# Score tiles run twelve steps ahead instead of sixteen, with the max-row transfers, job table, gate schedule and sync-queue order refitted

A Trainium2 kernel in raw Bass, reviewed for correctness before it was run.

## The reference

~~~python
import numpy as np
import jax
import jax.numpy as jnp
def _softmax(x, axis=-1):
    return jax.nn.softmax(x, axis=axis)
def _gelu(x):
    return jax.nn.gelu(x, approximate=True)
def _silu(x):
    return jax.nn.silu(x)
def _sigmoid(x):
    return jax.nn.sigmoid(x)
def _layernorm(x, axis=-1, eps=1e-05):
    m = jnp.mean(x, axis=axis, keepdims=True)
    v = jnp.var(x, axis=axis, keepdims=True)
    return (x - m) / jnp.sqrt(v + eps)
def _scatter_add(tgt, idx, src, axis=0):
    return tgt.at[idx].add(src)
def _segment_sum(src, seg, n):
    return jax.ops.segment_sum(src, seg, n)
kernel_name = 'mk_flamingo_gated_d1_seqx_r4_651f52'
def setup_inputs(seed: int=0):
    np.random.seed(seed)
    _w = jnp.asarray
    def _rec_inputs():
        import jax
        import jax.numpy as jnp
        _rk = jax.random.key(seed)
        x = 7.22e-05 + 1 * jax.random.normal(jax.random.fold_in(_rk, 1), (8, 256, 512), jnp.float32)
        _lenS = 256 - jax.random.randint(jax.random.fold_in(_rk, 7), (8,), 0, max(1, 256 // 4) + 1, jnp.int32)
        _lenS2 = 256 - jax.random.randint(jax.random.fold_in(_rk, 8), (8,), 0, max(1, 256 // 4) + 1, jnp.int32)
        _ctx_2048P = jax.random.normal(jax.random.fold_in(_rk, 11), (8, 16, 512), jnp.float32)
        _ctx_2048c = jax.random.dirichlet(jax.random.fold_in(_rk, 511), 0.3 * jnp.ones((16,), jnp.float32), (8, 256))
        _ctx_2048t = jnp.einsum('bsk,bkd->bsd', _ctx_2048c, _ctx_2048P)
        _ctx_2048t = _ctx_2048t * jax.lax.rsqrt(jnp.mean(jnp.square(_ctx_2048t)) + 1e-12) * 0.953939
        ctx_2048 = 4.13588e-05 + 0.999923 * (_ctx_2048t + 0.3 * jax.random.normal(jax.random.fold_in(_rk, 611), (8, 256, 512), jnp.float32))
        _g = jax.random.normal(jax.random.fold_in(_rk, 9001), (2, 1), jnp.float32)
        _g = jnp.sign(_g) * jnp.maximum(jnp.abs(_g), 1.0) + (_g == 0) * 1.0
        g_xattn = _g[0]
        g_ffn = _g[1]
        return (x, ctx_2048, g_xattn, g_ffn)
    x, ctx_2048, g_xattn, g_ffn = _rec_inputs()
    def _L0_xattn_setup():
        import jax, jax.numpy as jnp
        import numpy as np
        B, D, N, H = (4, 256, 512, 16)
        HD = D // H
        def rotate_half(x):
            x1 = x[..., 0::2]
            x2 = x[..., 1::2]
            return jnp.stack((-x2, x1), axis=-1).reshape(x.shape)
        def apply_cached_rotary_emb(freqs, t):
            return t * freqs[0] + rotate_half(t) * freqs[1]
        key = jax.random.key(seed)
        ks = jax.random.split(key, 13)
        s = 1.0 / np.sqrt(D)
        inp = {'query': jax.random.normal(ks[0], (B, D, N), jnp.float32), 'key': jax.random.normal(ks[1], (B, D, N), jnp.float32), 'value': jax.random.normal(ks[2], (B, D, N), jnp.float32), 'encoding': jax.random.normal(ks[3], (2, 1, 1, N, HD), jnp.float32), 'Wq': jax.random.normal(ks[4], (D, D), jnp.float32) * s, 'bq': jax.random.normal(ks[5], (D,), jnp.float32) * s, 'Wk': jax.random.normal(ks[6], (D, D), jnp.float32) * s, 'bk': jax.random.normal(ks[7], (D,), jnp.float32) * s, 'Wv': jax.random.normal(ks[8], (D, D), jnp.float32) * s, 'bv': jax.random.normal(ks[9], (D,), jnp.float32) * s, 'Wm': jax.random.normal(ks[10], (D, D), jnp.float32) * s, 'bm': jax.random.normal(ks[11], (D,), jnp.float32) * s}
        return inp
    _L0_xattn_all = _L0_xattn_setup()
    _L0_xattn_in = {k: v for k, v in _L0_xattn_all.items() if k in ('encoding', 'Wq', 'bq', 'Wk', 'bk', 'Wv', 'bv', 'Wm', 'bm')}
    del _L0_xattn_all
    def _L0_ffn_setup():
        import jax, jax.numpy as jnp
        import numpy as np
        B, S, D, M, E, K = (4, 512, 512, 1024, 8, 2)
        def _routed_moe(x, gate_w, w0, w1, wo):
            T = x.shape[0]
            logits = jnp.einsum('td,de->te', x, gate_w)
            top_logits, top_idx = jax.lax.top_k(logits, K)
            top_w = jax.nn.softmax(top_logits, axis=-1)
            cw = jnp.zeros((T, E), dtype=x.dtype).at[jnp.arange(T)[:, None], top_idx].add(top_w)
            out = jnp.zeros_like(x)
            for e in range(E):
                h = jax.nn.silu(x @ w0[e]) * (x @ w1[e])
                out = out + cw[:, e:e + 1] * (h @ wo[e])
            return out
        key = jax.random.key(seed)
        ks = jax.random.split(key, 5)
        inputs = jax.random.normal(ks[0], (B, S, D), dtype=jnp.float32)
        gate_w = jax.random.normal(ks[1], (D, E), dtype=jnp.float32) * D ** (-0.5)
        w0 = jax.random.normal(ks[2], (E, D, M), dtype=jnp.float32) * D ** (-0.5)
        w1 = jax.random.normal(ks[3], (E, D, M), dtype=jnp.float32) * D ** (-0.5)
        wo = jax.random.normal(ks[4], (E, M, D), dtype=jnp.float32) * M ** (-0.5)
        decoder_segment_ids = jax.random.randint(jax.random.fold_in(key, 1), (B, S), 0, 2).astype(jnp.int32)
        decoder_positions = jnp.tile(jnp.arange(S, dtype=jnp.int32)[None, :], (B, 1))
        return {'inputs': inputs, 'gate_w': gate_w, 'w0': w0, 'w1': w1, 'wo': wo, 'decoder_segment_ids': decoder_segment_ids, 'decoder_positions': decoder_positions}
    _L0_ffn_all = _L0_ffn_setup()
    _L0_ffn_in = {k: v for k, v in _L0_ffn_all.items() if k in ('gate_w', 'w0', 'w1', 'wo', 'decoder_segment_ids', 'decoder_positions')}
    del _L0_ffn_all
    return {'x': x, 'ctx_2048': ctx_2048, 'g_xattn': g_xattn, 'g_ffn': g_ffn, 'L0_xattn_encoding': _L0_xattn_in['encoding'], 'L0_xattn_Wq': _L0_xattn_in['Wq'], 'L0_xattn_bq': _L0_xattn_in['bq'], 'L0_xattn_Wk': _L0_xattn_in['Wk'], 'L0_xattn_bk': _L0_xattn_in['bk'], 'L0_xattn_Wv': _L0_xattn_in['Wv'], 'L0_xattn_bv': _L0_xattn_in['bv'], 'L0_xattn_Wm': _L0_xattn_in['Wm'], 'L0_xattn_bm': _L0_xattn_in['bm'], 'L0_ffn_gate_w': _L0_ffn_in['gate_w'], 'L0_ffn_w0': _L0_ffn_in['w0'], 'L0_ffn_w1': _L0_ffn_in['w1'], 'L0_ffn_wo': _L0_ffn_in['wo'], 'L0_ffn_decoder_segment_ids': _L0_ffn_in['decoder_segment_ids'], 'L0_ffn_decoder_positions': _L0_ffn_in['decoder_positions']}
def reference(x, ctx_2048, g_xattn, g_ffn, L0_xattn_encoding, L0_xattn_Wq, L0_xattn_bq, L0_xattn_Wk, L0_xattn_bk, L0_xattn_Wv, L0_xattn_bv, L0_xattn_Wm, L0_xattn_bm, L0_ffn_gate_w, L0_ffn_w0, L0_ffn_w1, L0_ffn_wo, L0_ffn_decoder_segment_ids, L0_ffn_decoder_positions):
    import jax
    import jax.numpy as jnp
    def _L0_xattn_ref(query, key, value, encoding, Wq, bq, Wk, bk, Wv, bv, Wm, bm):
        import jax, jax.numpy as jnp
        import numpy as np
        B, D, N, H = (4, 256, 512, 16)
        HD = D // H
        def rotate_half(x):
            x1 = x[..., 0::2]
            x2 = x[..., 1::2]
            return jnp.stack((-x2, x1), axis=-1).reshape(x.shape)
        def apply_cached_rotary_emb(freqs, t):
            return t * freqs[0] + rotate_half(t) * freqs[1]
        b, d_model, n = query.shape
        def proj(W, bias, x):
            return jnp.einsum('oi,bin->bon', W, x) + bias[None, :, None]
        q = proj(Wq, bq, query).reshape(b, HD, H, n)
        k = proj(Wk, bk, key).reshape(b, HD, H, n)
        v = proj(Wv, bv, value).reshape(b, HD, H, n)
        q = jnp.transpose(apply_cached_rotary_emb(encoding, jnp.transpose(q, (0, 2, 3, 1))), (0, 3, 1, 2))
        k = jnp.transpose(apply_cached_rotary_emb(encoding, jnp.transpose(k, (0, 2, 3, 1))), (0, 3, 1, 2))
        scores = jnp.einsum('bdhn,bdhm->bhnm', q, k) / np.float32(np.sqrt(HD))
        prob = jax.nn.softmax(scores, axis=-1)
        x = jnp.einsum('bhnm,bdhm->bdhn', prob, v)
        out = jnp.einsum('oi,bin->bon', Wm, x.reshape(b, d_model, n)) + bm[None, :, None]
        return out
    def _L0_ffn_ref(inputs, gate_w, w0, w1, wo, decoder_segment_ids, decoder_positions):
        import jax, jax.numpy as jnp
        import numpy as np
        B, S, D, M, E, K = (4, 512, 512, 1024, 8, 2)
        def _routed_moe(x, gate_w, w0, w1, wo):
            T = x.shape[0]
            logits = jnp.einsum('td,de->te', x, gate_w)
            top_logits, top_idx = jax.lax.top_k(logits, K)
            top_w = jax.nn.softmax(top_logits, axis=-1)
            cw = jnp.zeros((T, E), dtype=x.dtype).at[jnp.arange(T)[:, None], top_idx].add(top_w)
            out = jnp.zeros_like(x)
            for e in range(E):
                h = jax.nn.silu(x @ w0[e]) * (x @ w1[e])
                out = out + cw[:, e:e + 1] * (h @ wo[e])
            return out
        b, s, d = inputs.shape
        x = inputs.reshape(b * s, d)
        out = _routed_moe(x, gate_w, w0, w1, wo)
        return out.reshape(b, s, d)
    x = x + jnp.tanh(g_xattn[0]) * _L0_xattn_ref(_layernorm(x, axis=-1), ctx_2048, ctx_2048, L0_xattn_encoding, L0_xattn_Wq, L0_xattn_bq, L0_xattn_Wk, L0_xattn_bk, L0_xattn_Wv, L0_xattn_bv, L0_xattn_Wm, L0_xattn_bm)
    x = x + jnp.tanh(g_ffn[0]) * _L0_ffn_ref(_layernorm(x, axis=-1), L0_ffn_gate_w, L0_ffn_w0, L0_ffn_w1, L0_ffn_wo, L0_ffn_decoder_segment_ids, L0_ffn_decoder_positions)
    return x
_drawn_inputs = setup_inputs
def setup_inputs(seed=0):
    import zlib
    import numpy as np
    out = dict(_drawn_inputs(seed))
    spreads = {}
    factors = {}
    for name, (base, spread) in spreads.items():
        noise = np.random.default_rng([zlib.crc32(name.encode()), seed]).standard_normal(out[name].shape)
        drawn = base * np.exp(spread * noise) if base else spread * noise
        out[name] = jnp.asarray(drawn.astype(out[name].dtype))
    for name, factor in factors.items():
        out[name] = (out[name] * factor).astype(out[name].dtype)
    return out
~~~

## The kernel before

This version passed the check below.

Parts that the change does not touch are left out, as marked.

~~~python
from contextlib import ExitStack
import numpy as np
import concourse.bass as bass
from concourse import mybir
F32 = mybir.dt.float32
I32 = mybir.dt.int32
U32 = mybir.dt.uint32
F16 = mybir.dt.float16
ALU = mybir.AluOpType
ACT = mybir.ActivationFunctionType
AX_X = mybir.AxisListType.X
ENG = mybir.EngineType
NB, D, N, H, HD = 8, 256, 512, 16, 16
NH = 2 * NB
EPS = 1e-5
NE, M = 8, 1024
REG = 2048 + 512
LEAST = 4
MAXT = 56
ROW, NUMBER = 528, 520
FIRST, LAST = -3, 17
class Sems:
    def __init__(self, nc, ctx):
        self.nc, self.ctx, self.by_name = nc, ctx, {}
    def __getitem__(self, name):
        if name not in self.by_name:
            self.by_name[name] = self.ctx.enter_context(self.nc.semaphore(name))
        return self.by_name[name]
class Chain:
    def __init__(self, eng, sem):
        self.eng, self.sem, self.n = eng, sem, 0
    def __call__(self, ins):
        ins.then_inc(self.sem, 1)
        self.n += 1
        self.eng.wait_ge(self.sem, self.n)
    def more(self, ins):
        ins.then_inc(self.sem, 1)
        self.n += 1
    def settle(self):
        self.eng.wait_ge(self.sem, self.n)
def jobs_at(ph, s):
    if ph == -3:
        return [("q", 0), ("k", 0)] if s == 0 else []
    if ph == -2:
        return [("q", 1), ("k", 1)] if s == 0 else []
    if ph == -1:
        return {0: [("q", 2)], 3: [("v", 0)], 6: [("v", 1)], 9: [("m", 0)], 10: [("k", 2)]}.get(s, [])
    a, prev, b = ph + 3, ph - 1, (ph - 3) // 2
    now, before, ahead, routed = 0 <= ph < NH, 0 <= prev < NH, a < NH, ph % 2 and 0 <= b < NB
    valued = ph >= 0 and ph + 2 < NH
    table = {0: [(ahead, "q", a)], 1: [(now, "m", 2 * ph + 1)], 2: [(ahead, "k", a)], 3: [(before, "n", 2 * prev + 1)],
             9: [(0 <= ph + 1 < NH, "m", 2 * ph + 2)]}
    if ph % 2 == 0:
        table |= {4: [(before, "b", prev)], 6: [(before, "o", prev - 1)], 8: [(before, "o", prev)], 12: [(valued, "v", ph + 2), (now, "n", 2 * ph)]}
    else:
        table |= {4: [(routed, "f", 2 * b)], 6: [(routed, "f", 2 * b + 1), (before, "b", prev)], 8: [(routed, "l", b)], 12: [(valued, "v", ph + 2)],
                  13: [(routed, "r", b)], 14: [(now, "n", 2 * ph)]}
    return [(kind, i) for due, kind, i in table.get(s, []) if due]
RING = (0, 2, 1)
SWAPPED = (5, 3)
OWN = {("k", 0): 6, ("o", NH - 1): 0, ("f", NH - 1): 1}
CUT, AHEAD = 6, 3
GATED = (0, 2, 5, 1, 4, 2, 2, 3, 2, 2, 6, 3, 6, 2, 4, 4)
SHARED = (4, 5, 7)
def homes():
    bank, ahead, count, last, held, turn = {}, {}, {}, {}, {b: 0 for b in SHARED}, 0
    def put(user, b):
        bank[user], ahead[user], last[b] = b, last.get(b), user
        if isinstance(user, tuple):
            held[b] += 1
            count[user] = held[b]
    for ph in range(FIRST, LAST + 1):
        for s in range(16):
            users = [32 * ph + 2 * s + j for j in range(2)] if 0 <= ph < NH else []
            for user in users + [j for j in jobs_at(ph, s) if j not in OWN]:
                if 0 <= ph < NH:
                    put(user, SHARED[turn % 3])
                    turn += 1
                else:
                    put(user, 7)
    return bank, ahead, count, held
BANK, IN_BANK, JOBS_TO, JOBS_IN = homes()
class Memory:
    def __init__(self, nc, ctx):
        self.nc, self.ctx = nc, ctx
        sb = self.sb
        self.psum = ctx.enter_context(nc.psum_tensor("psum", [128, 8, 512], F32))
        p = self.psum
        self.psS = [p[:, 0:2, :], p[:, 2:4, :]]
        self.psV = p[:, 6, :]
        self.Xs = nc.dram_tensor("Xs", (NE * REG, ROW), F32, kind="Internal").ap()
        self.far = nc.dram_tensor("far", (128,), F32, kind="Internal").ap()
        self.scr = nc.dram_tensor("scr", (2, 2, 2, 128, 512), F16, kind="Internal").ap()
# ... lines 94 to 118 left out
        flat = self.stg[:, :, :].rearrange("p r n -> p (r n)")
        stk = flat[:, 0:6144].bitcast(F16).rearrange("p (r w h n) -> p r w h n", r=3, w=2, h=4)
        self.stk = [stk[:, RING[r]] for r in range(3)]
        early = flat[:, 6144:12288].rearrange("p (b t n) -> p b t n", b=6, t=2)
        self.cx = [early[:, (b + 2) % 6] for b in range(6)] + [v[:, 1, i] for i in range(2)]
        self.Pb = self.wh[(0, 2)][:, :, :].rearrange("p a n -> p (a n)").bitcast(F32).rearrange("p (a h n) -> p a h n", a=2, h=4)
    def home(self, user):
        return self.psum[:, OWN[user] if user in OWN else BANK[user], :]
    def sb(self, name, shape, dt=F32):
        return self.ctx.enter_context(self.nc.sbuf_tensor(name, shape, dt))
    def attention(self):
# ... lines 130 to 147 left out
        self.bq, self.bv, self.bm, self.gx = sb("bq", [128, 2, 2]), sb("bv", [128, 2]), sb("bm", [128, 2]), sb("gx", [128, 1])
        self.fx, self.swap = sb("fx", [128, 2, 64]), sb("swap", [128, 128])
        self.big, self.bigs = sb("big", [128, 6 + NB]), sb("bigs", [128, 6 + NB])
        self.farb = sb("farb", [128, 128])
# ... lines 152 to 160 left out
        self.MX, self.m12 = sb("MX", [128, 2, 32]), sb("m12", [128, 2, 16], F16)
        self.mT = sb("mT", [32, 128], F16)
        self.warm = sb("warm", [128, 3])
        self.U, self.rs, self.ON, self.OT = sb("U", [128, 512]), sb("rs", [128, 16]), sb("ON", [128, 4, 128]), sb("OT", [128, 2, 512])
        self.inv, self.before, self.short = sb("inv", [128, 2]), sb("before", [128, 1]), sb("short", [128, 1])
    def experts(self):
        sb = self.sb
# ... lines 168 to 176 left out
def nth(i, of):
    return i // of + 1
def evacuated(eng, S, job):
    if job in OWN:
# ... lines 181 to 185 left out
def tensor_attention(pe, m, S):
    def turn(user):
        held = IN_BANK.get(user)
        if isinstance(held, tuple):
            evacuated(pe, S, held)
# ... lines 191 to 205 left out
    def swap_first(w):
        evacuated(pe, S, ("qk"[w], 0))
        pe.wait_ge(S["rope_in"], 80)
        pe.matmul(m.psum[:, SWAPPED[w], :], m.swap[:, :], m.qb[:, w, :], start=True, stop=True).then_inc(S[f"swapped{w}"], 32)
    def values(i, ccs=(0, 1)):
        b, half = i // 2, i % 2
        bank = m.home(("v", i))
        pe.wait_ge(S[f"ctx{b}"], 16)
        for cc in ccs:
            c = 2 * half + cc
            for it in range(2):
                last = pe.matmul(bank[:, cc * 256:cc * 256 + 256], m.cx[b][:, it, c * 128:c * 128 + 128], m.wT[:, 2, it, :],
                                 start=(it == 0), stop=(it == 1))
        if 1 in ccs:
            last.then_inc(S["valued"], 1)
    def flip_max(i):
        pe.wait_ge(S["max_split"], i + 1)
# ... lines 223 to 274 left out
            last = pe.matmul(bank[:, 16:24], m.ones[:, :], m.CS[:, :], start=True, stop=True)
        if b == NB - 1:
            pe.matmul(bank[:, 16:24], m.ones[:, :], m.CS[:, :], start=True, stop=False)
            for i in range(2):
                last = pe.matmul(bank[:, 16:24], m.ones[:, :], m.SEL[:, i, :], start=False, stop=(i == 1))
        last.then_inc(S["ranked"], 1)
    def job(kind, i):
        turn((kind, i))
        if kind in "qk":
            project("qk".index(kind), i)
        else:
            {"v": values, "m": flip_max, "n": flip_sums, "b": flip_back, "o": project_out, "f": flip_x, "l": logits, "r": rank}[kind](i)
    def score_pair(hb, i):
        p, n0, tile = i // 4, i % 4 * 128, hb * 16 + i
        if tile >= 2:
            pe.wait_ge(S["maxed"], tile - 1)
        for w in range(2):
            pe.wait_ge(S[f"stk{hb % 3}{w}"], 96 * nth(hb, 3))
        for u in (1, 0):
            rows = slice(64 * u, 64 * u + 48)
            last = pe.matmul(m.psS[tile % 2][:, u, :], m.stk[hb % 3][rows, 0, p, n0:n0 + 128], m.stk[hb % 3][rows, 1, p, :],
                             start=True, stop=True, tile_position=(64 * u, 0))
        last.then_inc(S["scored"], 1)
    def flipped_tile(hb, g, c, hh):
        p, u, tile = 2 * g + hh // 2, hh % 2, hb * 32 + g * 16 + c * 4 + hh
        rows = slice(64 * u, 64 * u + 50)
        turn(tile)
        if c == 0 and hh == 0:
            pe.wait_ge(S[f"mrow{hb % 3}"], 64 * (2 * (hb // 3) + g + 1))
            pe.wait_ge(S["const_rows"], 3)
        pe.matmul(m.home(tile), m.stk[hb % 3][rows, 1, p, c * 128:c * 128 + 128], m.stk[hb % 3][rows, 0, p, :],
                  start=True, stop=True, tile_position=(64 * u, 0)).then_inc(S["flip_scored"], 1)
    def weigh(hb, g, c):
        b, t, i = hb // 2, hb % 2, hb * 2 + g
        pe.wait_ge(S["exped"], 4 * (4 * i + c) + 4)
        if c == 0:
            evacuated(pe, S, ("v", 2 * b + 1))
            if i:
                pe.wait_ge(S["U"], i)
            else:
                evacuated(pe, S, ("k", 0))
        for hh in range(4):
            last = pe.matmul(m.psV[32 * hh:32 * hh + 32, :], m.vT[:, b % 2, c, 8 * t + 4 * g + hh, :], m.Pb[:, c % 2, hh, :],
                             start=(c == 0), stop=(c == 3), tile_position=(0, 32 * hh), skip_group_check=True)
        last.then_inc(S["weighed"], 1)
    def early(n, bank=m.psum[:, SHARED[0], :]):
        pe.wait_ge(S["dve_step"], 1)
        if bank is m.psV:
            evacuated(pe, S, ("k", 0))
        for i in range(n):
            pe.matmul(bank, m.zero[:, 0:64].bitcast(F16), m.zero[:, 0:256].bitcast(F16), start=True, stop=True)
    EARLY_IDLE = {("q", 0): 20, ("k", 1): 24}
    def first_gate(lo, hi):
        pe.wait_ge(S["maxed"], 16 * NH)
        pe.wait_ge(S["first_rows"], 16)
        for i in range(lo, hi):
            w, j = i // 24, i // 12 % 2
# ... lines 332 to 336 left out
    def second_gate(lo, hi):
        pe.wait_ge(S["second_rows"], 16)
        for i in range(lo, hi):
            j, w = i // 24, i // 12 % 2
            if i == 0:
                pe.wait_ge(S["exped"], 32 * NH)
                for bank in (4, 5):
                    pe.wait_ge(S[f"bank{bank}_free"], JOBS_IN[bank])
            if i == 24:
                pe.wait_ge(S["hidden"], 2)
            last = gate_part(pe, m, m.xg, w, j, i % 12, (4, 2)[j] + w)
            if w == 1 and i % 12 == 11:
                last.then_inc(S["gated"], 1)
    def first_result(part):
        hp, wp = ((0, 0), (1, 0), (0, 1))[part]
        if part == 0:
            pe.wait_ge(S["U"], 2 * NH)
        if part < 2:
            pe.wait_ge(S[("h_upper_flipped", "h_lower_flipped")[hp]], 16)
        for c in range(8):
            if wp:
                pe.wait_ge(S["lower2"], c // 2 + 1)
            last = pe.matmul(m.psum[:, 6, :], m.hT[:, hp, c, :], m.wh[(0, 2)][:, wp, c * 512:c * 512 + 512],
                             start=(c == 0 and part == 0), stop=(c == 7 and part == 2))
        if part == 2:
            last.then_inc(S["result"], 1)
    ready = None
    for ph in range(FIRST, NH):
        is_t, is_s = 0 <= ph < NH, 0 <= ph + 1 < NH
        if ph == -1:
            early(20)
        for st in range(8):
            g, c = st // 4, st % 4
            for k in range(2):
                if is_t:
                    flipped_tile(ph, g, c, 2 * k)
                if is_s:
                    score_pair(ph + 1, 2 * st + k)
                if is_t:
                    flipped_tile(ph, g, c, 2 * k + 1)
                if k == 1:
                    if ready is not None:
                        weigh(*ready)
                    ready = (ph, g, c) if is_t else None
                s = 2 * st + k
                if ph == -1 and s in (1, 11):
                    project(s // 11, 2, its=(1,))
                if ph == -1 and s in (4, 7):
                    values(s // 7, ccs=(1,))
                if ph == NH - 1 and s:
                    first_gate(sum(GATED[:s]), sum(GATED[:s + 1]))
                if ph == -1 and s in (2, 5, 8, 9, 12, 13, 14, 15):
                    early(3)
                if ph == 0 and s < 3:
                    early(2, m.psV)
                if ph == -2 and s == 0:
                    swap_first(0)
                    swap_first(1)
                for kind, i in jobs_at(ph, s):
                    if (kind, i) in EARLY_IDLE:
                        early(EARLY_IDLE[(kind, i)])
                    if ph == -1 and kind in "qkv":
                        turn((kind, i))
                        if kind == "v":
                            values(i, ccs=(0,))
                        else:
                            project("qk".index(kind), i, its=(0,))
                    else:
                        job(kind, i)
    weigh(*ready)
    second_gate(0, 3)
    job("n", 2 * NH - 1)
    second_gate(3, 7)
    job("b", NH - 1)
    second_gate(7, 13)
    job("o", NH - 2)
    job("o", NH - 1)
    second_gate(13, 38)
    job("f", NH - 2)
    job("f", NH - 1)
# ... lines 417 to 423 left out
def gate_part(pe, m, rows, w, j, i, bank):
    k, xp, wp = i // 3, (0, 0, 1)[i % 3], (0, 1, 0)[i % 3]
    c = k * 1024 + j * 512
    return pe.matmul(m.psum[:, bank, :], rows[:, 4 * xp + k, :], m.wh[(0, w)][:, wp, c:c + 512], start=(i == 0), stop=(i == 11), skip_group_check=True)
def stack(eng, m, S, w, hb, us=(0, 1)):
    eng.wait_ge(S[f"scr{hb % 2}{w}"], 16 * nth(hb, 2))
# ... lines 430 to 432 left out
    for j, part in enumerate((0, 0, 1) if w == 0 else (0, 1, 0)):
        heads = m.scr[hb % 2, w, part].rearrange("(p u d) n -> u d p n", u=2, d=16)
        for u in us:
            r = 64 * u + 16 * j
            eng.dma_start(m.stk[hb % 3][r:r + 16, w, :, :], heads[u]).then_inc(S[f"stk{hb % 3}{w}"], 16)
def load_x(eng, m, S, io, b):
    eng.dma_start(m.xs[:, 2 * b:2 * b + 2, :], io["x"][b].rearrange("(t p) n -> p t n", p=128)).then_inc(S[f"x{b}"], 16)
# ... lines 440 to 454 left out
EARLY = ((0, 0), (1, 0))
def scalar_attention(act, m, S, io):
    def load(dst, name, sem):
        act.dma_start(dst[:], io[name]).then_inc(S[sem], 16)
    def root(call, lo, hi):
        act.wait_ge(S["var"], call)
# ... lines 461 to 484 left out
    def job(kind, i):
# ... lines 486 to 491 left out
        elif kind == "v":
            valued(i)
    def valued(i):
        b, half = i // 2, i % 2
        act.wait_ge(S["valued"], i + 1)
        if b >= 2:
            act.wait_ge(S["weighed"], 8 * (2 * b - 2))
# ... lines 499 to 504 left out
    def exps(hb, g, c, hh):
        tile, group = hb * 32 + g * 16 + c * 4 + hh, hb * 8 + g * 4 + c
        act.wait_ge(S["flip_scored"], tile + 1)
        if hh == 0 and group >= 2:
            act.wait_ge(S["weighed"], group - 1)
        act.activation(m.Pb[:, c % 2, hh, :], m.home(tile), ACT.Exp, scale=m.es[:, hb // 2:hb // 2 + 1]).then_inc(S["exped"], 1)
    def sums(i):
        act.wait_ge(S["weighed"], 4 * i + 4)
# ... lines 513 to 515 left out
    load(m.wT, "wT", "wT")
    for dst, nm in ((m.bq, "bq"), (m.fx, "fx"), (m.fT, "fT"), (m.swap, "swap"), (m.sgn, "sgn")):
        load(dst, nm, "rope_in")
    root(1, 0, 2)
    for dst, nm in ((m.bv, "bv"), (m.bm, "bm"), (m.gx, "gx"), (m.wmT, "wmT")):
        load(dst, nm, "small")
    for dst, nm in ((m.gw, "gw"), (m.gf, "gf"), (m.tri, "tri"), (m.ones, "ones"), (m.io8, "io8"), (m.route, "route"), (m.tok, "tok")):
        load(dst, nm, "router")
    for kind, i in jobs_at(-3, 0):
        job(kind, i)
# ... lines 526 to 538 left out
    for ph in range(-1, NH):
        for st in range(8):
            g, c = st // 4, st % 4
            for k in range(2):
                if 0 <= ph < NH:
                    for j in range(2):
                        exps(ph, g, c, 2 * k + j)
                if k == 1 and st in (0, 4):
                    i = 2 * ph + g - 1
                    if 0 <= i < 2 * NH:
                        sums(i)
                for kind, i in jobs_at(ph, 2 * st + k):
                    job(kind, i)
                s = 2 * st + k
                if ph % 2 and 0 <= (ph - 3) // 2 < NB and s == 8:
                    rows_upper((ph - 3) // 2)
# ... lines 555 to 598 left out
def place(m, e, w):
    return m.stg[:, (2, 1, 2)[w] if e == 0 else w, :]
def upper(act, m, S, e, w, c):
    cols = slice(1024 * c, 1024 * c + 1024)
# ... lines 603 to 629 left out
def scales(dve, step, m, S, e, w):
# ... lines 631 to 637 left out
    if w == 1:
        dve.reciprocal(m.scw[:, v], m.ivw[:, v]).then_inc(S["scales1"], 1)
        return
    step(dve.reciprocal(m.scw[:, v], m.ivw[:, v]))
    if w == 0:
# ... lines 643 to 658 left out
def newton(eng, step, y, ya, ve):
    for i in range(3):
# ... lines 661 to 664 left out
        if i < 2:
            step(last)
    return last
def norm(eng, m, S, b):
    for k in range(2):
# ... lines 670 to 672 left out
def vector_attention(dve, m, S):
# ... lines 674 to 686 left out
    def guess(b):
# ... lines 688 to 692 left out
        step.settle()
        for k in range(2):
            step.more(dve.tensor_scalar(m.vx[:, k:k + 1], m.mv[:, 2 * b + k, 1:2], EPS, None, ALU.add))
        step.settle()
        for k in range(2):
            step.more(dve.tensor_scalar(m.yxi[:, k:k + 1], m.vx[:, k:k + 1].bitcast(I32), 1, None, ALU.arith_shift_right))
        step.settle()
        for k in range(2):
            last = dve.tensor_scalar(m.rstd[:, 2 * b + k:2 * b + k + 1].bitcast(I32), m.yxi[:, k:k + 1], -1.0, float(0x5F3759DF), ALU.mult, ALU.add)
            if k == 0:
                step.more(last)
        last.then_inc(S["x_guess"], 1)
    def reduce_scores(hb, i):
        p, tile = i // 4, hb * 16 + i
        c0 = 16 * (p // 2) + 4 * (p % 2) + i % 4
        dve.wait_ge(S["scored"], tile + 1)
        dve.tensor_reduce(m.MX[:, hb % 2, c0:c0 + 9:8], m.psS[tile % 2], AX_X, ALU.max, negate=True).then_inc(S["maxed"], 1)
    def split_max(i):
        s = m.MX[:, i // 2 % 2, 16 * (i % 2):16 * (i % 2) + 16]
        dve.wait_ge(S["maxed"], 8 * i + 8)
        if i:
            dve.wait_ge(S["max_flipped"], i)
        step(dve.tensor_scalar(m.m12[:, 0, :], s, 2.0 ** -15, None, ALU.mult))
        dve.scalar_tensor_tensor(out=m.m12[:, 1, :], in0=s, scalar=2.0 ** -15, in1=m.m12[:, 0, :], op0=ALU.mult, op1=ALU.subtract).then_inc(S["max_split"], 1)
    def max_flipped(i):
        dve.wait_ge(S["max_flipped"], i + 1)
        if i:
            p = (i - 1) // 2
            dve.wait_ge(S[f"mrow{p % 3}"], 64 * (2 * (p // 3) + (i - 1) % 2 + 1))
        empties(dve.tensor_copy(m.mT[:, :], m.home(("m", i)).bitcast(F16)[0:32, 0:128]), S, ("m", i))
    def sums_flipped(i):
        hb, g = i // 2, i % 2
        dve.wait_ge(S["sums_flipped"], i + 1)
        if hb:
            dve.wait_ge(S["flipped_back"], hb)
        v = m.home(("n", i)).rearrange("p (t g e) -> p t g e", g=4, e=32)
        o = m.ON[:, :, g * 64:g * 64 + 64].rearrange("p t (g d) -> p t g d", d=16)
        step(dve.reciprocal(m.rs[:, :].rearrange("p (t g) -> p t g", g=4), v[:, :, :, 16]))
        rb = m.rs[:, :].rearrange("p (t g o) -> p t g o", g=4, o=1).to_broadcast([128, 4, 4, 16])
        empties(dve.tensor_tensor(o, v[:, :, :, 0:16], rb, ALU.mult), S, ("n", i))
    def out_done(i):
        dve.wait_ge(S["out_done"], i + 1)
        dve.wait_ge(S["biased"], i + 1)
        empties(dve.scalar_tensor_tensor(out=m.xs[:, i, :], in0=m.home(("o", i)), scalar=m.tg[:, 0:1], in1=m.xs[:, i, :],
                                         op0=ALU.mult, op1=ALU.add), S, ("o", i))
    def x1_stats(b, k):
        evacuated(dve, S, ("o", 2 * b + k))
        step.more(dve.bn_stats(m.bst2[:, k, :], m.xs[:, 2 * b + k, :]))
    def x1_guess(b):
        step.settle()
        if b:
            dve.wait_ge(S["x1_root"], b)
        for k in range(2):
            step.more(dve.bn_aggr(m.mv2[:, k, :], m.bst2[:, k, :]))
        step.settle()
        step(dve.tensor_scalar(m.ve[:, :], m.mv2[:, :, 1], EPS, 2.0 ** -20, ALU.add, ALU.mult))
        step(dve.tensor_scalar(m.yi[:, :], m.ve[:, :].bitcast(I32), 1, None, ALU.arith_shift_right))
# ... lines 750 to 812 left out
    def ranked(b):
# ... lines 814 to 816 left out
        if b == CUT:
            step.more(dve.tensor_copy(m.before[:, :], bank[:, 16:17]))
            step(dve.tensor_copy(rk, bank[:, 0:16].rearrange("p (i e) -> p i e", i=2)))
            step(dve.scalar_tensor_tensor(out=m.short[:, :], in0=m.before[:, :], scalar=128.0 * AHEAD, in1=m.before[:, :], op0=ALU.max, op1=ALU.subtract))
            empties(dve.tensor_scalar(rk[:, :, 0], rk[:, :, 0], m.short[:, 0:1], None, ALU.add), S, ("r", b))
            return
        if b == NB - 1:
            dve.tensor_copy(m.total[:, :], bank[:, 16:24]).then_inc(S["totals"], 1)
# ... lines 825 to 921 left out
    def scale(n, by):
# ... lines 923 to 931 left out
        step.more(dve.tensor_scalar(m.sbias[:, n, 0:1], m.bq[:, w, 0:1], m.sc[:, v], None, ALU.mult))
        return dve.tensor_scalar(m.sbias[:, n, 1:2], m.bq[:, w, 1:2], m.sc[:, v], None, ALU.mult)
    def first_scales():
        dve.wait_ge(S["largest_of_all"], 1)
# ... lines 936 to 940 left out
    def ctx_rows(to, b):
        dve.wait_ge(S[f"ctx{b}"], 16)
        return dve.tensor_reduce(to, m.cx[b].rearrange("p t n -> p (t n)"), AX_X, ALU.max, apply_absolute_value=True)
    def k_scale(b):
        if b == 1:
            dve.wait_ge(S["largest_of_all"], 2)
        scale(1 + b, m.bigs[:, 6 + b:7 + b]).then_inc(S["k_scale"], 1)
    dve.memset(m.epst[:, :], EPS).then_inc(S["eps"], 1)
    dve.memset(m.CS[:, :], 0.0).then_inc(S["eps"], 1)
    step(dve.memset(m.zero[:, :], 0.0))
    step.more(dve.memset(m.sums[:, :, 0:8], 0.0))
    step(dve.memset(m.Xr[:, :, :, 512:ROW], 0.0))
    stats(0, 2)
    variances(0, 2)
    dve.wait_ge(S["wT"], 16)
    step.more(dve.tensor_reduce(m.big[:, 0:2], m.wT[:, 0:2, :, :].rearrange("p w i o -> p w (i o)"), AX_X, ALU.max, apply_absolute_value=True))
    inverse(1, 0, 2)
    norm(dve, m, S, 0)
    largest()
    first_scales()
    dve.tensor_scalar(m.fT[:, 1, :], m.fT[:, 1, :], m.sgn[:, 0:1], None, ALU.mult).then_inc(S["signed"], 1)
    ctx_rows(m.big[:, 7:8], 1).then_inc(S["ctx_rows_largest"], 1)
    rope_steps(dve, step, m, S, 0, 0)
    rope_steps(dve, step, m, S, 1, 0)
    stats(2, 6)
    variances(2, 6)
    dve.wait_ge(S["std"], 2)
    dve.reciprocal(m.rstd[:, 2:6], m.rstd[:, 2:6]).then_inc(S["rstd_near"], 1)
    dve.wait_ge(S["rstd_near"], 1)
    norm(dve, m, S, 1)
    for ph in range(FIRST + 1, NH):
        for s in range(16):
            if 0 <= ph + 1 < NH:
                reduce_scores(ph + 1, s)
                if s in (7, 15):
                    split_max(2 * (ph + 1) + s // 8)
            for kind, i in jobs_at(ph, s):
                if kind in "mr":
                    job(kind, i)
            router(ph, s)
            spread(ph, s)
            for kind, i in jobs_at(ph, s):
                if kind not in "mr":
                    job(kind, i)
    b = NB - 1
    dve.wait_ge(S["weighed"], 8 * NH)
    vector_upper(dve, m, S, 0, 2, 0)
    vector_upper(dve, m, S, 0, 2, 1)
    job("n", 2 * NH - 1)
    hidden(dve, m, S, 0, 0)
    hidden(dve, m, S, 0, 1)
    hidden_scale(dve, m, S, 0)
    lower(dve, m, S, 0, 2, 0)
    job("o", NH - 2)
    x1_stats(b, 0)
    job("o", NH - 1)
    x1_stats(b, 1)
    x1_guess(b)
    last_root(b)
    x1_apply(b, 0)
    x1_apply(b, 1)
    hidden_lower(dve, m, S, 0)
    lower(dve, m, S, 0, 2, 1)
    lower(dve, m, S, 0, 2, 2)
# ... lines 1005 to 1013 left out
    places(b)
    return step
def pool_attention(pool, m, S):
    step = Chain(pool, S["pool_step"])
    for r in range(3):
        pool.memset(m.stk[r][:, 1, :, :], 2.0 ** 15).then_inc(S["const_rows"], 1)
        pool.wait_ge(S["const_rows"], r + 1)
    pool.memset(m.vT[:, :, :, :, 16:32], 1.0).then_inc(S["const_rows"], 1)
# ... lines 1022 to 1054 left out
    def places(b):
        v = slice(2 * b, 2 * b + 2)
        PM = m.PM
# ... lines 1058 to 1106 left out
            count((ph - 3) // 2)
            places((ph - 3) // 2)
    for i in range(2):
        for k in range(2):
            scatter(NB - 2, i, k)
    rows_lower(pool, m, S, NB - 1)
    pool.wait_ge(S["rows_lower"], NB)
    for i in range(2):
        for k in range(2):
            scatter(NB - 1, i, k)
def sync_attention(sp, m, S, io, out):
    def swap(w, hb):
        evacuated(sp, S, ("qk"[w], hb))
        if hb:
            sp.wait_ge(S[f"roped{w}"], hb)
        for j in range(2):
            sp.dma_start(m.qs[j:127 + j:2, w, :], m.qb[1 - j:128 - j:2, w, :]).then_inc(S[f"swapped{w}"], 16)
    def keep(w, hb):
        sp.wait_ge(S[f"roped{w}"], hb + 1)
        if hb >= 2:
            sp.wait_ge(S[f"stk{(hb - 2) % 3}{w}"], 96 * nth(hb - 2, 3))
        sp.dma_start(m.scr[hb % 2, w].rearrange("j p n -> p j n"), m.q12[:, w]).then_inc(S[f"scr{hb % 2}{w}"], 16)
    def max_rows(i):
        hb, g = i // 2, i % 2
        evacuated(sp, S, ("m", i))
        if hb >= 3:
            sp.wait_ge(S["flip_scored"], 32 * (hb - 2))
        for j in range(2):
            for u in range(2):
                r, n = 64 * u + 48 + j, 16 * j + 8 * u
                dst = m.stk[hb % 3][r:r + 1, 0, 2 * g:2 * g + 2, :].rearrange("j h (t n) -> j (h t) n", n=128)
                sp.dma_start(dst, m.mT[n:n + 8, :]).then_inc(S[f"mrow{hb % 3}"], 16)
    def fill_rows(n):
        sp.wait_ge(S["signed"], 2)
        for i in range(n, n + 4):
            r = i // LEAST * REG + i % LEAST * 128
            sp.dma_start(m.Xs[r:r + 128, :], m.zero[:, :]).then_inc(S["filled"], 16)
    def keep_x1(b):
        evacuated(sp, S, ("o", 2 * b))
        evacuated(sp, S, ("o", 2 * b + 1))
        sp.dma_start(out[256 * b:256 * b + 256, :].rearrange("(t p) n -> p t n", p=128), m.xs[:, 2 * b:2 * b + 2, :]).then_inc(S["x1_out" if b < CUT else "x1_last"], 16)
    def far_write(b):
        sp.wait_ge(S["ctx_rows_largest"], b)
        if b > 2:
            sp.wait_ge(S["far_read"], 16 * (b - 2))
        sp.dma_start(m.far.rearrange("(p n) -> p n", n=1), m.big[:, 6 + b:7 + b]).then_inc(S["far_written"], 16)
    def far_read(b):
        sp.wait_ge(S["far_written"], 16 * (b - 1))
        if b > 2:
            sp.wait_ge(S["far_largest"], b - 2)
        sp.dma_start(m.farb[:, :], m.far.rearrange("(p n) -> p n", p=1).to_broadcast([128, 128])).then_inc(S["far_read"], 16)
    load_x(sp, m, S, io, 0)
    load_ctx(sp, m, S, io, 0)
    sp.wait_ge(S["rope_in"], 80)
    load_x(sp, m, S, io, 1)
    load_ctx(sp, m, S, io, 1)
    load_x(sp, m, S, io, 2)
    keep(0, 0)
    swap(0, 1)
    keep(1, 0)
    stack(sp, m, S, 0, 0, (0,))
    stack(sp, m, S, 1, 0, (0,))
    swap(1, 1)
    keep(0, 1)
    stack(sp, m, S, 0, 1)
    swap(0, 2)
    keep(1, 1)
    stack(sp, m, S, 1, 1)
    max_rows(0)
    swap(1, 2)
    keep(0, 2)
    max_rows(1)
    swap(0, 3)
    keep(1, 2)
    far_write(2)
    swap(1, 3)
    stack(sp, m, S, 0, 2)
    stack(sp, m, S, 1, 2)
    far_read(2)
    keep(0, 3)
    max_rows(2)
    load_x(sp, m, S, io, 3)
    keep(1, 3)
    fill_rows(0)
    fill_rows(4)
    load_ctx(sp, m, S, io, 3)
    for ph in range(1, NH):
        a, b = ph + 3, (ph + 4) // 2
        if ph + 2 < NH:
            stack(sp, m, S, 0, ph + 2)
            stack(sp, m, S, 1, ph + 2)
        if ph == 14:
            sp.wait_ge(S["flip_scored"], 32 * 14)
            load_weights(sp, m, S, io, 0, 1)
        if a < NH:
            swap(0, a)
        max_rows(2 * ph + 1)
        if ph == 14:
            sp.dma_start(out[256 * NB:256 * NB + 128, :], m.zero[:, 0:512]).then_inc(S["out_padded"], 16)
            load_weights(sp, m, S, io, 0, 2)
        if ph % 2 and ph <= 7:
            load_x(sp, m, S, io, (ph + 7) // 2)
        if ph % 2 == 0 and ph <= 8:
            load_ctx(sp, m, S, io, (ph + 6) // 2)
        if a < NH:
            swap(1, a)
        if ph < 4:
            fill_rows(8 * ph)
        if ph % 2 and 0 <= (ph - 3) // 2 < NB - 1:
            keep_x1((ph - 3) // 2)
        if ph % 2 == 0 and b < NB:
            far_write(b)
        if a < NH:
            keep(0, a)
        if ph % 2 == 0 and b < NB:
            far_read(b)
        if ph + 1 < NH:
            max_rows(2 * ph + 2)
        if a < NH:
            keep(1, a)
        if ph < 4:
            fill_rows(8 * ph + 4)
        if ph == 8:
            sp.wait_ge(S["projected"], 4 * 4)
            sp.wait_ge(S["valued"], 2 * 4)
            sp.wait_ge(S["ctx_rows_largest"], 3)
            load_weights(sp, m, S, io, 0, 0)
        if ph == 14:
            for n in range(2):
                sp.wait_ge(S[f"scatter{n}"], 64 * CUT // 2)
            sp.wait_ge(S["x1_out"], 16 * CUT)
            load_rows(sp, m, slice(0, 128), m.xT, slice(0, 128)).then_inc(S["first_rows"], 16)
            load_notes(sp, m, slice(0, 128), slice(0, 128)).then_inc(S["first_notes"], 16)
            load_rows(sp, m, slice(128, 256), m.xg, slice(0, 128)).then_inc(S["second_rows"], 16)
    load_weights(sp, m, S, io, 1, 1)
    sp.wait_ge(S["x_noted"], 1)
    load_notes(sp, m, slice(128, 256), slice(0, 128)).then_inc(S["second_notes"], 16)
    sp.wait_ge(S["flip_scored"], 32 * NH)
    load_weights(sp, m, S, io, 1, 0)
    sp.wait_ge(S["gated"], 2)
    load_rows(sp, m, slice(256, 384), m.xT, slice(0, 128)).then_inc(S["rows_in"], 16)
    flip_hidden(sp, m, S, 0, "h_upper")
    keep_x1(NB - 1)
    flip_hidden(sp, m, S, 0, "h_lower")
    sp.wait_ge(S["x_noted"], 2)
    load_notes(sp, m, slice(256, 384), slice(0, 128)).then_inc(S["rows_in"], 16)
def flip_hidden(sp, m, S, T, done):
    passed(sp, S, done, T + 1)
# ... lines 1255 to 1259 left out
def load_rows(sp, m, rows, to, part):
    return sp.dma_start_transpose(out=to[:, :, part], in_=m.Xs[rows, :].bitcast(F16)[:, 0:1024])
def load_notes(sp, m, rows, part):
    return sp.dma_start(m.xm[part, :], m.Xs[rows, 512:ROW])
WHY = "an expert has at most 2048 tokens"
def passed(eng, S, name, count):
    if isinstance(count, int) and count == 0:
        return
    eng.wait_ge(S[name], count)
class Steps:
# ... lines 1270 to 1285 left out
    def loop_rows(self, i):
        return [(bass.ds(i * 128 + (self.rows + 320), 128), slice(0, 128))]
    def last_rows(self):
        halves = self.next_rows or [0, 64]
        return [(bass.ds(halves[u], 64), slice(64 * u, 64 * u + 64)) for u in range(2)]
    def run(self, step):
        e, r = self.e, self.rows
# ... lines 1293 to 1300 left out
def tensor_experts(pe, m, S, nc):
    def both(parity, e, out, rows, w, wp, cols, start, stop):
        if parity is None:
            return pe.matmul(out, rows, m.wh[(e % 2, w)][:, wp, cols], start=start, stop=stop)
        pe.matmul(out[0:64, :], rows[:, 0:64], m.W[:, bass.ds(parity, 1), w, wp, cols], start=start, stop=stop,
                  tile_position=(0, 0), skip_group_check=True)
        return pe.matmul(out[64:128, :], rows[:, 64:128], m.wh[(e % 2, w)][:, wp, cols], start=start, stop=stop,
                         tile_position=(0, 64), skip_group_check=True)
    def gate(T, e, parity=None):
# ... lines 1310 to 1365 left out
def scalar_experts(act, m, S, nc):
    act.wait_ge(S["plan"], 1)
    def step(P, e, e2, nxt, mark):
        T = P + 1
# ... lines 1370 to 1433 left out
def vector_experts(dve, m, S, nc, chain):
    CI, CF, NI, NF = m.CI, m.CF, m.NI, m.NF
# ... lines 1436 to 1462 left out
    hidden_lower(dve, m, S, 1)
    before = NF[:, 0:8]
    dve.wait_ge(S["plan"], 1)
    chain(dve.tensor_copy(m.odd[:, :], m.oddI[:, :]))
    chain.more(dve.tensor_scalar(m.other[:, :], m.odd[:, :], m.half, None, ALU.mult))
    chain.more(dve.scalar_tensor_tensor(out=CF[:, 0:8], in0=m.odd[:, :], scalar=-64.0, in1=m.eb, op0=ALU.mult, op1=ALU.add))
    chain.more(dve.tensor_tensor(CF[:, 8:16], m.odd[:, :], m.turned, ALU.mult))
    chain(dve.tensor_scalar(before[:, 1:8], m.sums[:, 0, 8:15], 64.0, float(-REG - 64), ALU.mult, ALU.add))
    chain(dve.tensor_tensor(before[:, 1:8], before[:, 1:8], m.odd[:, 1:8], ALU.mult))
    chain.more(dve.tensor_tensor(CI[:, 41:48], before[:, 1:8], m.eb[:, 1:8], ALU.add))
    chain.more(dve.tensor_scalar(CI[:, 33:41], CF[:, 0:8], 64.0, None, ALU.add))
    chain.more(dve.tensor_scalar(m.mine[:, :], m.other[:, :], -1.0, 1.0, ALU.mult, ALU.add))
# ... lines 1475 to 1479 left out
    def blend(out, mine, other, e):
        chain(dve.tensor_scalar(m.theirs[:, 0:1], other, m.other[:, e:e + 1], None, ALU.mult))
        return dve.scalar_tensor_tensor(out=out, in0=mine, scalar=m.mine[:, e:e + 1], in1=m.theirs[:, 0:1], op0=ALU.mult, op1=ALU.add)
    def blend_share(out, mine, other, e):
        chain(blend(out, mine, other, e))
# ... lines 1485 to 1492 left out
    def step(P, e, e2, nxt, mark):
        T = P + 1
        if e2 is not None:
            undo_result(dve, m, S, P)
        if e is None:
            end_in(dve, dve.tensor_copy, m, S, 1)
            aim(dve, m, S, P)
            return
        weights(e, mark)
        for j in range(2):
# ... lines 1503 to 1631 left out
def _layout(x):
# ... lines 1633 to 1639 left out
    a["fT"] = np.tile(f, (8, 1, 1))
    a["fx"] = x["L0_xattn_encoding"].reshape(2, 128, 64).transpose(1, 0, 2)
    a["swap"] = np.eye(128, dtype=np.float32)[np.arange(128) ^ 1]
    a["sgn"] = np.tile(np.array([[-1.0], [1.0]], np.float32), (64, 1))
    b = np.stack([x["L0_xattn_bq"][perm], x["L0_xattn_bk"][perm]])
# ... lines 1645 to 1655 left out
    a["route"] = np.tile(route, (128, 1))
# ... lines 1657 to 1659 left out
    for n in ("w0", "w1", "wo"):
        a[n] = x["L0_ffn_" + n]
    return {n: cp(v) for n, v in a.items()}
def kernel(**inputs):
    import concourse.bacc as _bacc
# ... lines 1665 to 1667 left out
    for name, a in _layout(inputs).items():
        arrays[f"in_{name}"] = a
        io[name] = nc.dram_tensor(f"in_{name}", a.shape, mybir.dt.from_np(a.dtype), kind="ExternalInput").ap()
    out = nc.dram_tensor("out_0", (NB * D + 128, N), F32, kind="ExternalOutput").ap()
    program(nc, io, out)
    r = _run(nc, [arrays], core_ids=[0])
    return r.results[0]["out_0"][:NB * D].reshape(NB, D, N)
~~~

## The change

Score pairs and their max reductions are decoupled from the phase boundary. `scored_at` places tile `16 * ph + s + LEAD` with `LEAD = 12`, so scores start four steps later in phase -1 and the last four tiles of each head block fall in steps 0 to 3 of its own phase. The max flips, early projections and gate matmuls move to match. Each max-row transfer becomes two strided DMAs instead of four, so `mrow` counts 32 per half block. The sync queue is reordered so that swaps and keeps are issued when their data is ready.

~~~diff
--- before.py
+++ after.py
@@ -43,25 +43,29 @@
         return [("q", 0), ("k", 0)] if s == 0 else []
     if ph == -2:
         return [("q", 1), ("k", 1)] if s == 0 else []
     if ph == -1:
-        return {0: [("q", 2)], 3: [("v", 0)], 6: [("v", 1)], 9: [("m", 0)], 10: [("k", 2)]}.get(s, [])
+        return {4: [("q", 2)], 6: [("v", 0)], 8: [("v", 1)], 10: [("k", 2)], 12: [("m", 0)]}.get(s, [])
     a, prev, b = ph + 3, ph - 1, (ph - 3) // 2
     now, before, ahead, routed = 0 <= ph < NH, 0 <= prev < NH, a < NH, ph % 2 and 0 <= b < NB
     valued = ph >= 0 and ph + 2 < NH
-    table = {0: [(ahead, "q", a)], 1: [(now, "m", 2 * ph + 1)], 2: [(ahead, "k", a)], 3: [(before, "n", 2 * prev + 1)],
-             9: [(0 <= ph + 1 < NH, "m", 2 * ph + 2)]}
+    table = {0: [(ahead, "q", a)], 2: [(ahead, "k", a)], 3: [(before, "n", 2 * prev + 1)], 13: [(0 <= ph + 1 < NH, "m", 2 * ph + 2)]}
     if ph % 2 == 0:
-        table |= {4: [(before, "b", prev)], 6: [(before, "o", prev - 1)], 8: [(before, "o", prev)], 12: [(valued, "v", ph + 2), (now, "n", 2 * ph)]}
+        table |= {4: [(before, "b", prev), (now, "m", 2 * ph + 1)], 6: [(before, "o", prev - 1)], 8: [(before, "o", prev)],
+                  12: [(valued, "v", ph + 2), (now, "n", 2 * ph)]}
     else:
-        table |= {4: [(routed, "f", 2 * b)], 6: [(routed, "f", 2 * b + 1), (before, "b", prev)], 8: [(routed, "l", b)], 12: [(valued, "v", ph + 2)],
-                  13: [(routed, "r", b)], 14: [(now, "n", 2 * ph)]}
+        table |= {4: [(routed, "f", 2 * b), (now, "m", 2 * ph + 1)], 6: [(routed, "f", 2 * b + 1), (before, "b", prev)], 8: [(routed, "l", b)], 12: [(valued, "v", ph + 2)],
+                  13: [(0 <= ph + 1 < NH, "m", 2 * ph + 2), (routed, "r", b)], 14: [(now, "n", 2 * ph)]}
     return [(kind, i) for due, kind, i in table.get(s, []) if due]
 RING = (0, 2, 1)
 SWAPPED = (5, 3)
 OWN = {("k", 0): 6, ("o", NH - 1): 0, ("f", NH - 1): 1}
 CUT, AHEAD = 6, 3
-GATED = (0, 2, 5, 1, 4, 2, 2, 3, 2, 2, 6, 3, 6, 2, 4, 4)
+LEAD = 12
+def scored_at(ph, s):
+    tile = 16 * ph + s + LEAD
+    return divmod(tile, 16) if 0 <= tile < 16 * NH else None
+GATED = (0, 0, 0, 0, 4, 2, 3, 4, 3, 4, 6, 4, 6, 3, 5, 4)
 SHARED = (4, 5, 7)
 def homes():
     bank, ahead, count, last, held, turn = {}, {}, {}, {}, {b: 0 for b in SHARED}, 0
     def put(user, b):
@@ -299,9 +303,9 @@
         p, u, tile = 2 * g + hh // 2, hh % 2, hb * 32 + g * 16 + c * 4 + hh
         rows = slice(64 * u, 64 * u + 50)
         turn(tile)
         if c == 0 and hh == 0:
-            pe.wait_ge(S[f"mrow{hb % 3}"], 64 * (2 * (hb // 3) + g + 1))
+            pe.wait_ge(S[f"mrow{hb % 3}"], 32 * (2 * (hb // 3) + g + 1))
             pe.wait_ge(S["const_rows"], 3)
         pe.matmul(m.home(tile), m.stk[hb % 3][rows, 1, p, c * 128:c * 128 + 128], m.stk[hb % 3][rows, 0, p, :],
                   start=True, stop=True, tile_position=(64 * u, 0)).then_inc(S["flip_scored"], 1)
     def weigh(hb, g, c):
@@ -361,32 +365,32 @@
         if part == 2:
             last.then_inc(S["result"], 1)
     ready = None
     for ph in range(FIRST, NH):
-        is_t, is_s = 0 <= ph < NH, 0 <= ph + 1 < NH
+        is_t = 0 <= ph < NH
         if ph == -1:
             early(20)
         for st in range(8):
             g, c = st // 4, st % 4
             for k in range(2):
                 if is_t:
                     flipped_tile(ph, g, c, 2 * k)
-                if is_s:
-                    score_pair(ph + 1, 2 * st + k)
+                if scored_at(ph, 2 * st + k):
+                    score_pair(*scored_at(ph, 2 * st + k))
                 if is_t:
                     flipped_tile(ph, g, c, 2 * k + 1)
                 if k == 1:
                     if ready is not None:
                         weigh(*ready)
                     ready = (ph, g, c) if is_t else None
                 s = 2 * st + k
-                if ph == -1 and s in (1, 11):
+                if ph == -1 and s in (5, 11):
                     project(s // 11, 2, its=(1,))
-                if ph == -1 and s in (4, 7):
-                    values(s // 7, ccs=(1,))
+                if ph == -1 and s in (7, 9):
+                    values(s // 9, ccs=(1,))
                 if ph == NH - 1 and s:
                     first_gate(sum(GATED[:s]), sum(GATED[:s + 1]))
-                if ph == -1 and s in (2, 5, 8, 9, 12, 13, 14, 15):
+                if ph == -1 and s >= 12:
                     early(3)
                 if ph == 0 and s < 3:
                     early(2, m.psV)
                 if ph == -2 and s == 0:
@@ -717,9 +721,9 @@
     def max_flipped(i):
         dve.wait_ge(S["max_flipped"], i + 1)
         if i:
             p = (i - 1) // 2
-            dve.wait_ge(S[f"mrow{p % 3}"], 64 * (2 * (p // 3) + (i - 1) % 2 + 1))
+            dve.wait_ge(S[f"mrow{p % 3}"], 32 * (2 * (p // 3) + (i - 1) % 2 + 1))
         empties(dve.tensor_copy(m.mT[:, :], m.home(("m", i)).bitcast(F16)[0:32, 0:128]), S, ("m", i))
     def sums_flipped(i):
         hb, g = i // 2, i % 2
         dve.wait_ge(S["sums_flipped"], i + 1)
@@ -969,12 +973,13 @@
     dve.wait_ge(S["rstd_near"], 1)
     norm(dve, m, S, 1)
     for ph in range(FIRST + 1, NH):
         for s in range(16):
-            if 0 <= ph + 1 < NH:
-                reduce_scores(ph + 1, s)
-                if s in (7, 15):
-                    split_max(2 * (ph + 1) + s // 8)
+            if scored_at(ph, s):
+                hb, i = scored_at(ph, s)
+                reduce_scores(hb, i)
+                if i in (7, 15):
+                    split_max(2 * hb + i // 8)
             for kind, i in jobs_at(ph, s):
                 if kind in "mr":
                     job(kind, i)
             router(ph, s)
@@ -1131,12 +1136,10 @@
         evacuated(sp, S, ("m", i))
         if hb >= 3:
             sp.wait_ge(S["flip_scored"], 32 * (hb - 2))
         for j in range(2):
-            for u in range(2):
-                r, n = 64 * u + 48 + j, 16 * j + 8 * u
-                dst = m.stk[hb % 3][r:r + 1, 0, 2 * g:2 * g + 2, :].rearrange("j h (t n) -> j (h t) n", n=128)
-                sp.dma_start(dst, m.mT[n:n + 8, :]).then_inc(S[f"mrow{hb % 3}"], 16)
+            dst = m.stk[hb % 3][48 + j:113 + j:64, 0, 2 * g:2 * g + 2, :].rearrange("u h (t n) -> u (h t) n", n=128)
+            sp.dma_start(dst, m.mT[16 * j:16 * j + 16, :]).then_inc(S[f"mrow{hb % 3}"], 16)
     def fill_rows(n):
         sp.wait_ge(S["signed"], 2)
         for i in range(n, n + 4):
             r = i // LEAST * REG + i % LEAST * 128
@@ -1174,20 +1177,20 @@
     stack(sp, m, S, 1, 1)
     max_rows(0)
     swap(1, 2)
     keep(0, 2)
+    swap(0, 3)
     max_rows(1)
-    swap(0, 3)
     keep(1, 2)
     far_write(2)
     swap(1, 3)
     stack(sp, m, S, 0, 2)
     stack(sp, m, S, 1, 2)
     far_read(2)
     keep(0, 3)
-    max_rows(2)
     load_x(sp, m, S, io, 3)
     keep(1, 3)
+    max_rows(2)
     fill_rows(0)
     fill_rows(4)
     load_ctx(sp, m, S, io, 3)
     for ph in range(1, NH):
@@ -1199,18 +1202,17 @@
             sp.wait_ge(S["flip_scored"], 32 * 14)
             load_weights(sp, m, S, io, 0, 1)
         if a < NH:
             swap(0, a)
+            swap(1, a)
         max_rows(2 * ph + 1)
         if ph == 14:
             sp.dma_start(out[256 * NB:256 * NB + 128, :], m.zero[:, 0:512]).then_inc(S["out_padded"], 16)
             load_weights(sp, m, S, io, 0, 2)
         if ph % 2 and ph <= 7:
             load_x(sp, m, S, io, (ph + 7) // 2)
         if ph % 2 == 0 and ph <= 8:
             load_ctx(sp, m, S, io, (ph + 6) // 2)
-        if a < NH:
-            swap(1, a)
         if ph < 4:
             fill_rows(8 * ph)
         if ph % 2 and 0 <= (ph - 3) // 2 < NB - 1:
             keep_x1((ph - 3) // 2)
@@ -1219,12 +1221,12 @@
         if a < NH:
             keep(0, a)
         if ph % 2 == 0 and b < NB:
             far_read(b)
+        if a < NH:
+            keep(1, a)
         if ph + 1 < NH:
             max_rows(2 * ph + 2)
-        if a < NH:
-            keep(1, a)
         if ph < 4:
             fill_rows(8 * ph + 4)
         if ph == 8:
             sp.wait_ge(S["projected"], 4 * 4)
~~~

## The check

The check is the build for the chip, then a run in the instruction-level simulator with its race detector on. The run must end, and the outputs must be finite and agree with the reference within bounds. The ways it can end:

A. it passes
B. a data race: two accesses to the same memory (SBUF, PSUM or DRAM) that nothing orders, a PSUM bank conflict among them
C. a semaphore race: a wait that different increments can meet, or an increment or clear that is not ordered with a wait and can change what the wait sees
D. deadlock or hang: instructions wait on each other for ever, whether the build finds the cycle, the simulator stops, or the run times out
E. NaN or inf turns up in an output or on the way
F. wrong values: finite, but they differ from the reference by more than the check allows
G. a read of memory that was never written or still holds another tile's data, or an access out of bounds
H. the build refuses the kernel: no space, an operand or instruction that the hardware rules do not allow, or a check of the builder such as low-precision accumulation
I. the chip stops the program with an error

## The review, before the run

**Least trusted: the tensor queue in the last phase.** The new lead moves the final scores. `scored_at(15, s)` gives tile 252 + s, so tiles 252 to 255 are scored at steps 0 to 3 of phase 15. Before, every score of block 15 was issued in phase 14.

The same loop runs `if ph == NH - 1 and s: first_gate(sum(GATED[:s]), sum(GATED[:s + 1]))`. `GATED` now starts with four zeros and still sums to 48, so at s = 1 the call is `first_gate(0, 0)`. Its matmul loop is empty, but its waits stand above the loop: `pe.wait_ge(S["maxed"], 16 * NH)`. That is a wait for 256.

- At step 1 the tensor engine has issued `score_pair(15, 13)`, tile 253. Tiles 254 and 255 come later in its own queue.
- `maxed` rises by one per `reduce_scores`, which first waits `scored >= tile + 1`. At most 254 tiles are scored, so `maxed` stops at 254.
- Vector then waits at step 2 for `scored >= 255`. Only the blocked tensor queue can supply that.

Nothing shown increments `maxed` elsewhere, and `split_max` (`8 * i + 8`) depends on its being exact. The zeros suggest that the gate was meant to start at step 4, after tile 255. However, the call is guarded by `s`, not by `hi > lo`. This is the unsatisfiable wait that the Trainium skill's "Debugging Trainium Hangs" lists first among causes. In the old version `maxed` could reach 256 without any phase 15 score, so the same wait was harmless.

**Max-row DMAs.** The destination is partitions 48+j and 112+j, [2, 8, 128]; the source is `mT[16*j:16*j+16]`, [16, 128]. Source row 16j + 8u + k lands where it did before.
- The two shapes differ by more than a unit dimension. A builder check, or a split of the source that steps partitions in a later dimension, is a lesser risk. The skill's "DMA: Bandwidth & Descriptors" says that the partition comes from dim 0 only.
- Strided partitions as such are already used by `swap` (`m.qs[j:127 + j:2, ...]`).
- Rows 48, 49, 112 and 113 are outside the 48 rows that `score_pair` reads per half, so concurrent scores do not overlap them.

**`mrow` counts.** Two DMAs of 16 give 32 per call. Both visible waits became `32 * (...)`. `max_flipped(i)` waits for the transfers of i-1 before it rewrites `mT`, so different halves cannot satisfy one another's wait.

**Max chain.** `split_max(2ph+1)` is at step 3 and its flip at step 4. `split_max(2ph+2)` is at step 11 and its flip at step 13. `m12` reuse waits for the previous flip, which comes earlier in tensor order. Flipped tiles need the rows at steps 8 and 0, after those flips.

**Job table and banks.** The odd and even overrides of key 4 both carry the `m` job, and odd key 13 keeps it before `r`. `homes()` uses the same table, so the bank counts follow. In phase -1 the halves pair up: q2 at 4/5, v0 at 6/7, v1 at 8/9, k2 at 10/11, and m0 at 12. All are in bank 7, while `early` uses bank 4.

**Sync queue.** `swap(0, 3)` now precedes `max_rows(1)`, which waits for a step 4 job. `max_rows(2ph+2)` now follows `keep(1, a)`, which is safe if the k rope ends within the phase. `max_rows(0)` still precedes `swap(1, 2)`, so the rope of k2 must not be due on Vector before m0 at step 12. The body of `spread` is not shown, so this stays a second possible hang.

**Ring reuse.** Scores of a block still end before its last flipped tile in tensor order, so the `flip_scored` wait visible in `max_rows` still covers them. The numerics are unchanged.

Chances: A 3%, B 2%, C 1%, D 88%, E 0%, F 1%, G 1%, H 4%, I 0%.

Forecast: D.

## The result

The version deadlocked.

~~~text
DeadlockException: Deadlock detected!
simulate(): machine quiescent with 9 timeline(s) still parked — deadlock:
  core 0 I-22669: parked on DeviceAcquire { device: Engine { engine: Pool, component: WAIT_STAGE }, role: OTHER, parts: DeviceParts { mask: 65535, mode: 0 } }
  core 0 I-4046: parked on SemWait { wait: SyncWait { sync_type: semaphore, id: 113, ant_name: Some("maxed"), wait_mode: sem_ge_imm, wait_value: Some(256), wait_reg: None }, receive_overhead_ns: 12 }
  core 0 I-5980: parked on SemWait { wait: SyncWait { sync_type: semaphore, id: 121, ant_name: Some("flip_scored"), wait_mode: sem_ge_imm, wait_value: Some(485), wait_reg: None }, receive_overhead_ns: 4 }
  core 0 I-7720: parked on SemWait { wait: SyncWait { sync_type: semaphore, id: 112, ant_name: Some("scored"), wait_mode: sem_ge_imm, wait_value: Some(255), wait_reg: None }, receive_overhead_ns: 7 }
  core 0 I-7723: parked on DeviceAcquire { device: Engine { engine: DVE, component: WAIT_STAGE }, role: OTHER, parts: DeviceParts { mask: 65535, mode: 0 } }
  core 0 I-9087: parked on SemWait { wait: SyncWait { sync_type: semaphore, id: 219, ant_name: Some("peaks2"), wait_mode: sem_ge_imm, wait_value: Some(1), wait_reg: None }, receive_overhead_ns: 35 }
  core 0 I-9090: parked on DeviceAcquire { device: Engine { engine: Pool, component: WAIT_STAGE }, role: OTHER, parts: DeviceParts { mask: 65535, mode: 0 } }
  core 0 I-9902: parked on SemWait { wait: SyncWait { sync_type: semaphore, id: 124, ant_name: Some("bank5_free"), wait_mode: sem_ge_imm, wait_value: Some(52), wait_reg: None }, receive_overhead_ns: 0 }
  Core 0: PE waits for DVE, DVE waits for PE.
  The program has branches, so an instruction said to be still to come may never run.
  Core 0: PE is stuck at I-4046 (EventSemaphore, just before kernel.py:309): maxed (Sem113) is 254 and must be >= 256. DVE I-7720 (TensorReduce, kernel.py:713) would add 1, but DVE is stuck at it; 1 more instruction would add to it.
  Core 0: DVE is stuck at I-7720 (TensorReduce, kernel.py:713): scored (Sem112) is 254 and must be >= 255. PE I-4052 (Matmult, kernel.py:299) would add 1, but comes 4 instructions after I-4046, where PE is stuck; 1 more instruction would add to it.
  Core 0: SP is stuck at I-9902 (EventSemaphore, just before kernel.py:1141): bank5_free (Sem124) is 51 and must be >= 52. ACT I-6010 (Activation, kernel.py:483) would add 1, but comes 18 instructions after I-5980, where ACT is stuck; 1 more instruction would add to it.
[cut]
~~~

## The repair

A later version passed the same check. Against the failing version:

~~~diff
--- before.py
+++ after.py
@@ -381,19 +381,19 @@
                 if k == 1:
                     if ready is not None:
                         weigh(*ready)
                     ready = (ph, g, c) if is_t else None
                 s = 2 * st + k
                 if ph == -1 and s in (5, 11):
                     project(s // 11, 2, its=(1,))
                 if ph == -1 and s in (7, 9):
                     values(s // 9, ccs=(1,))
-                if ph == NH - 1 and s:
+                if ph == NH - 1 and GATED[s]:
                     first_gate(sum(GATED[:s]), sum(GATED[:s + 1]))
                 if ph == -1 and s >= 12:
                     early(3)
                 if ph == 0 and s < 3:
                     early(2, m.psV)
                 if ph == -2 and s == 0:
                     swap_first(0)
                     swap_first(1)
                 for kind, i in jobs_at(ph, s):
~~~

## Why

**The fault.** An empty call of `first_gate` still executes its waits, and the change turned some of the calls empty. The lines that meet are these:

- `if ph == NH - 1 and s:` calls `first_gate(sum(GATED[:s]), sum(GATED[:s + 1]))`.
- `GATED = (0, 0, 0, 0, 4, ...)` makes the call at step 1 `first_gate(0, 0)`. No gate matmul is issued.
- `pe.wait_ge(S["maxed"], 16 * NH)` stands above the loop over `range(lo, hi)`. It asks for 16 * 16 = 256.
- `tile = 16 * ph + s + LEAD`, with `LEAD = 12`, puts tiles 252 to 255 at steps 0 to 3 of phase 15.

**Code order on the tensor queue, phase 15.** Step 0 issues `score_pair(15, 12)`, tile 252. Step 1 issues `score_pair(15, 13)`, tile 253, and then reaches the empty gate call. Tiles 254 and 255 are issued at steps 2 and 3, behind the wait.

**Code order on Vector.** Step 1 reduces tile 253, and `maxed` becomes 254. Step 2 calls `reduce_scores` for tile 254, which waits `scored >= 255`.

So the tensor engine waits for two more reductions. Vector waits for a score that stands later in the tensor queue. The tool prints both halves: `maxed (Sem113) is 254 and must be >= 256`, and `scored (Sem112) is 254 and must be >= 255`. It adds that the releasing `PE I-4052 (Matmult, kernel.py:299)` comes 4 instructions after the stuck `I-4046`. Counting lines from the diff's hunk headers, 309 is the matmul of `flipped_tile`, 299 is in `score_pair`, and 713 is the reduction. The next matmul behind the wait is thus not a gate, which fits an empty call.

The wait for `flip_scored` at 485 is a consequence. By step 1 the tensor engine has issued four flipped tiles of block 15, so the count is 15 * 32 + 4 = 484. The next exponential needs 485.

**Why the old version passed.** Its condition `is_s` was false in phase 15, so all 256 score tiles were issued by the end of phase 14. Every entry of its `GATED` after the first was nonzero, so the guard `s` meant the same as "there is gate work".

**The repair.** One line changes: `if ph == NH - 1 and GATED[s]:`. The first call moves to step 4, as `first_gate(0, 4)`. `score_pair(15, 15)`, tile 255, is then already ahead of it, and Vector's reductions for steps 2 and 3 can bring `maxed` to 256.

This is a cure. The wait still precedes every gate matmul, and only calls without work are dropped. Of the three empty calls, those at steps 1 and 2 are fatal by this order. At step 3 tile 255 stands before the call. There are no other lines in the repair, so the job table, the halved `mrow` counts, the two-DMA max rows and the sync order are all unchanged in the version that passed.

**Not settled.** The Pool entries, the `peaks2` wait and the sync engine's wait for `bank5_free` at 52 depend on lines left out above. They are consistent with queues held up by the cycle, and the one-line repair released them. Which accesses need all 256 reductions before the first gate matmul is also not shown, because the bank choice in `first_gate` is left out.

## On a chip

It would hang on a chip too: each engine runs its own instruction stream, and the wait stands in the tensor queue ahead of the only matmuls that can lead to its release. This rests on the code's order and on the Trainium skill's "Debugging Trainium Hangs", which lists unsatisfiable semaphore waits among the causes of hangs; no chip run is shown.

## The review in hindsight

The review was right in letter and cause. What decided it was evaluating `first_gate` for an empty range instead of reading the leading zeros of `GATED` as "nothing happens": "Its matmul loop is empty, but its waits stand above the loop". Counting score tiles up to that point in tensor order then gave 254 against 256, and Vector's matching wait for 255. The tool printed the same three numbers.

Its other suspicions were lesser and are now closed as far as this check goes. The shapes of the two max-row DMAs and the order of `max_rows(0)` before `swap(1, 2)` both stand unchanged in the repaired version, which passed.

One small point was left open. The review names the step 1 call but does not say which of the empty calls are harmful. Those at steps 1 and 2 are; at step 3 tile 255 has already been issued.

## What to carry to other kernels

When a schedule table gains zero entries, trace what a call with an empty range still executes: waits placed above the loop run even when the loop does not. When work is moved later, list every wait that asks for its final count and check that, in the waiting engine's own queue, every instruction that the count depends on stands before it. A guard that tests the step number instead of the amount of work agrees with the table only while every entry at the steps that it admits is nonzero.
